# A change to a kernel

A Trainium2 kernel in raw Bass. Each change is traced through the code before it is run; then its result is given, and at the end why.

## The inputs

From the reference program:

~~~python
kernel_name = 'mk_conv_attn_hybrid_d2_conv_nhwc384_r4_f24f1f'
~~~

The reference program's inputs, by name, type and shape:

~~~text
x: float32 [32, 16, 16, 96]
L0_conv_w_qkv: float32 [96, 288]
L0_conv_b_qkv: float32 [288]
L0_conv_w_proj: float32 [96, 96]
L0_conv_b_proj: float32 [96]
L1_attn_qkv_w: float32 [96, 288]
L1_attn_qkv_b: float32 [288]
L1_attn_proj_w: float32 [96, 96]
L1_attn_proj_b: float32 [96]
L1_attn_lambda_k1: float32 [12, 8]
L1_attn_lambda_v1: float32 [12, 8]
L1_attn_lambda_k2: float32 [12, 8]
L1_attn_lambda_v2: float32 [12, 8]
L1_ffn_gate_w: float32 [96, 4]
L1_ffn_gate_b: float32 [4]
L1_ffn_w1: float32 [4, 96, 384]
L1_ffn_b1: float32 [4, 384]
L1_ffn_w2: float32 [4, 384, 96]
L1_ffn_b2: float32 [4, 96]
~~~

## The kernel

This version passes the check below. Parts that the changes do not touch are left out, as marked.

~~~python
from contextlib import ExitStack
import math
import numpy as np
# ... lines 4 to 9 stand in the diff
ACT = mybir.ActivationFunctionType
AX = mybir.AxisListType
B, HI, WI, C = 32, 16, 16, 96
WS = 8
NH, HD = 12, 8
T = WS * WS
TP = 2 * T
IM = 2
NB = B // IM
NI = HI * WI // TP
NP = IM * NI
N = IM * HI * WI
NIT = HI * WI
NW = N // T
NWI = NIT // T
HP = NH // 2
PARTS = 3
SLOTS = 6
KROWS = 2 * SLOTS * HD
MROWS = 2 * NH
# ... lines 30 to 33 left out
NE, HID = 4, 4 * C
CH = HID // 128
FT = 512
NFT = NB * N // FT
FP = FT // TP
NPA = NB * NP
VW = 32
def build(nc, x, w0, b0, wp0, bp0, w1a, b1a, wp1, bp1, lk1, lv1, lk2, lv2, gw, gb, ew1, eb1, ew2, eb2, out):
    with ExitStack() as ctx:
        def sb(name, shape, dt=F32):
            return ctx.enter_context(nc.sbuf_tensor(name, shape, dt))
        def sem(name):
            return ctx.enter_context(nc.semaphore(name))
        ident = sb("ident", [128, 128])
        group_mean = sb("group_mean", [C, C])
        head_of = sb("head_of", [C, NH])
        head_rows = sb("head_rows", [NH, C])
# ... lines 51 to 56 left out
        lower = sb("lower", [128, NE, NE])
        minus_half = sb("minus_half", [128, NP])
        ln_eps = sb("ln_eps", [128, NP])
        wqkv0 = sb("wqkv0", [C + 1, 3 * C])
# ... lines 61 to 66 stand in the diff
        wproj1 = sb("wproj1", [C, C])
        bproj1 = sb("bproj1", [C + 1, C])
        gate_w = sb("gate_w", [C + 1, NE])
        up_w = sb("up_w", [C + 1, NE, HID])
        down_w = sb("down_w", [128, NE, CH, C])
        down_b = sb("down_b", [C, NE])
        lam_in = sb("lam_in", [NH, 4, HD])
        lam_prod = sb("lam_prod", [NH, 2, HD])
        lam_sum = sb("lam_sum", [NH, 2])
        lam_exp = sb("lam_exp", [NH, 2])
        lam_dif = sb("lam_dif", [NH, 1])
        lam_keep = sb("lam_keep", [NH, 1])
        lam_col = sb("lam_col", [C, 1])
        t2_all = sb("t2_all", [128, NPA, C])
        h2T_all = sb("h2T_all", [C + 1, NB * N])
        scores = sb("scores", [128, NPA, NE])
# ... lines 83 to 99 left out
        q_packed = [sb1(f"q_packed{u}", [KROWS + MROWS, HP, N], BF16) for u in range(2)]
        k_packed = sb1("k_packed", [KROWS, HP, N], BF16)
        k_split = [sb1(f"k_split{u}", [KROWS + MROWS, HP, NW, 2, T], BF16) for u in range(2)]
        v_heads = [sb1(f"v_heads{u}", [128, NW, HP, VW]) for u in range(2)]
        neg_max = sb1("neg_max", [128, NH])
        neg_max_parts = sb1("neg_max_parts", [128, MROWS], BF16)
        probs = [sb1(f"probs{p}", [128, HP, TP]) for p in range(2)]
        o_sb = sb1("o_sb", [C, IM, 2 * NIT])
        o_rden = sb1("o_rden", [128, NI * NH])
        o_norm = sb1("o_norm", [128, NP * NH, HD])
# ... lines 110 to 131 left out
        g_shift = sb("g_shift", [128, NPA, NE])
        g_exp = sb("g_exp", [128, NPA, NE])
        g_sum = sb("g_sum", [128, NPA])
        g_rsum = sb("g_rsum", [128, NPA])
        g_prob = sb("g_prob", [128, NPA, NE])
        g_above = sb("g_above", [128, NPA, NE, NE])
        g_equal = sb("g_equal", [128, NPA, NE, NE])
        g_rank = sb("g_rank", [128, NPA * NE])
# ... lines 140 to 146 stand in the diff
        mix_dram = nc.dram_tensor("mix_dram", [NPA, NE, 128], F32, kind="Internal").ap()
        parts_dram = nc.dram_tensor("parts_dram", [2, 2, PARTS, C, N], BF16, kind="Internal").ap()
        ps = ctx.enter_context(nc.psum_tensor("ps", [128, 8, 512], F32))
# ... lines 150 to 155 left out
        v_ps = ps[:, FRONT, 0:NW * HP * HD].rearrange("p (w a d) -> p w a d", w=NW, d=HD)
        s_ps = ps[:, S_BANKS:S_BANKS + 2, 0:HP * T].rearrange("p b (h s) -> p b h s", s=T)
        pT_ps = ps[:, P_BANKS:P_BANKS + 2, 0:3 * TP]
        max_ps = ps[KROWS:KROWS + MROWS, P_BANKS, 3 * TP:3 * TP + TP // 2].bitcast(BF16)
        o_ps = ps[0:C, OUT_B, :]
        oT1_ps = ps[:, TAIL_A, 0:NI * NH * 16].rearrange("p (h d) -> p h d", d=16)
# ... lines 162 to 170 left out
        gate_ps = ps[:, TAIL_B, 0:NP * NE].rearrange("p (q e) -> p q e", q=NP)
        up_ps = [ps[:, n, :] for n in range(4)]
        down_ps = [ps[0:C, 4 + n, :] for n in range(2)]
# ... lines 174 to 176 left out
        experts_loaded = sem("experts_loaded")
# ... lines 178 to 181 left out
        mix_loaded = [sem(f"mix_loaded{u}") for u in range(2)]
# ... lines 183 to 185 left out
        consts_ready = sem("consts_ready")
# ... lines 187 to 193 left out
        lam_col_ready = sem("lam_col_ready")
        lam_col_copied = sem("lam_col_copied")
# ... lines 196 to 201 stand in the diff
        gn_stats_ready = sem("gn_stats_ready")
        gmean_ready = sem("gmean_ready")
# ... lines 204 to 268 left out
        h2T_kept = sem("h2T_kept")
        gate_ready = sem("gate_ready")
        gate_copied = sem("gate_copied")
        g_step = sem("g_step")
        g_shift_ready = sem("g_shift_ready")
        g_exp_ready = sem("g_exp_ready")
# ... lines 275 to 282 stand in the diff
        out_ready = sem("out_ready")
        blk = ctx.enter_context(nc.Block())
# ... lines 285 to 288 left out
        def is_first(t):
            return isinstance(t, int) and t == 0
        def after(k, u, n):
            return k + (u + n) // 2, (u + n) % 2
        def schedule(eng, iteration):
            def one(b):
                iteration(b // 2, b % 2, b + 2 < NB, b + 1 < NB, b < NB, 1 <= b <= NB, b >= 2)
            for b in range(2):
                one(b)
            with eng.Fori(1, NB // 2 - 1) as k:
                for u in range(2):
                    iteration(k, u, True, True, True, True, True)
            for b in range(NB - 2, NB + 2):
                one(b)
        @blk.sync
        def _(sp):
            def load(dst, src, s):
                sp.dma_start(dst, src).then_inc(s, 16)
            def load_block(dst, k, u, s):
                for im in range(IM):
                    for wr in range(NI):
                        for wc in range(2):
                            src = x[bass.ds(IM * (2 * k + u) + im, 1), wr * WS:(wr + 1) * WS, wc * WS:(wc + 1) * WS, :]
                            load(dst[wc * T:(wc + 1) * T, im * NI + wr, :], src.rearrange("b i j c -> (b i) j c"), s)
            def pack(k, u):
                n = nth(k, u)
                for s, part3 in enumerate((q_part3, k_part3)):
                    if s == 1:
                        if not is_first(k):
                            sp.wait_ge(shifted_ready, NP * (n - 2))
                        if not (is_first(k) and u == 0):
                            sp.wait_ge(k_split_ready, n - 1)
                    sp.wait_ge(part3, n)
                    sp.dma_start(parts_dram[u, s, :, :, :].rearrange("a c n -> c a n"), parts[s][:, :, :])\
                        .then_inc(parts_stored, 16)
                sp.wait_ge(parts_stored, 32 * n)
                half = SLOTS * HD
                for s, dst in enumerate((q_packed[u], k_packed)):
                    for part, slot, count in ((0, 0, 3), (1, 3, 2), (2, 5, 1)):
                        for odd in range(2):
                            src = parts_dram[u, s, :, odd * C // 2:(odd + 1) * C // 2, :]\
                                .rearrange("a (d h) n -> a d (h n)", d=HD)
                            src = src[part:part + 1].broadcast_to([count, HD, HP * N]) if s == 0 else src[0:count]
                            at = odd * half + slot * HD
                            load(dst[at:at + count * HD, :, :].rearrange("p h n -> p (h n)"), src, packed_loaded)
            load_block(x_in[0], 0, 0, x_loaded[0])
            load(wqkv0[0:C, :], w0, weights_loaded)
            load(wqkv0[C:C + 1, :], b0.rearrange("(a n) -> a n", a=1), weights_loaded)
            load_block(x_in[1], 0, 1, x_loaded[1])
            load(wproj0[0:C, :], wp0, weights_loaded)
            load(wproj0[C:C + 1, :], bp0.rearrange("(a n) -> a n", a=1), weights_loaded)
            load(wqkv1[0:C, :], w1a, weights_loaded)
            load(wqkv1[C:C + 1, :], b1a.rearrange("(a n) -> a n", a=1), weights_loaded)
            load(wproj1[:, :], wp1, weights_loaded)
            for n, a in enumerate((lk1, lv1, lk2, lv2)):
# ... lines 344 to 349 stand in the diff
            load(up_w[0:C, :, :], ew1.rearrange("e c n -> c e n"), experts_loaded)
            load(up_w[C:C + 1, :, :], eb1.rearrange("(a e) n -> a e n", a=1), experts_loaded)
            load(down_w[:, :, :, :].rearrange("p e c n -> p (e c) n"),
                 ew2.rearrange("e (c p) n -> p (e c) n", p=128), experts_loaded)
            sp.dma_start(down_b[:, :], eb2.rearrange("e n -> n e"), allow_slow_non_contiguous=True)\
                .then_inc(experts_loaded, 16)
            def fetch(k, u):
                met(sp)
                sp.wait_ge(x_kept, nth(k, u) - 2)
                sp.wait_ge(xT_ready, nth(k, u) - 2)
# ... lines 360 to 363 left out
            with sp.Fori(1, NB // 2 - 1) as k:
# ... lines 365 to 367 left out
            pack(NB // 2 - 1, 0)
            pack(NB // 2 - 1, 1)
            sp.wait_ge(mixT_copied, 1)
            mix_v = mix_dram.rearrange("(b t) e n -> (t e) b n", b=2)
            sp.dma_start(mix_v, mixT[:, :, :]).then_inc(mix_stored, 16)
            sp.wait_ge(mix_stored, 16)
            def load_mix(t, u):
                src = mix_dram[bass.ds(t * FP, FP), :, :].rearrange("(a t) e n -> a (t e n)", a=1)
                load(mix_rows[u][:, :, :, :].rearrange("p t e n -> p (t e n)"), src.broadcast_to([C, FP * NE * 128]),
                     mix_loaded[u])
            def store(k, u):
                sp.wait_ge(out_ready, nth(k, u))
                for im in range(2):
                    for wc in range(2):
                        for wr in range(2):
                            dst = out[bass.ds(2 * (2 * k + u) + im, 1), wr * WS:(wr + 1) * WS,
                                      wc * WS:(wc + 1) * WS, :]
                            sp.dma_start(dst.rearrange("b i j c -> (b i) j c"),
                                         out_sb[u][wc * T:(wc + 1) * T, im * NI + wr, :]).then_inc(out_stored[u], 16)
            load_mix(0, 0)
            load_mix(1, 1)
            for u in range(2):
                sp.wait_ge(scaled_step, 7 * (u + 1))
                load_mix(2 + u, u)
                store(0, u)
            with sp.Fori(1, NFT // 2 - 1) as k:
                for u in range(2):
                    sp.wait_ge(scaled_step, 7 * nth(k, u))
                    load_mix(2 * k + u + 2, u)
                    store(k, u)
            for u in range(2):
                store(NFT // 2 - 1, u)
            for u in range(2):
                sp.wait_ge(out_stored[u], 16 * 8 * (NFT // 2))
        @blk.gpsimd
        def _(pool):
# ... lines 404 to 409 left out
            pool.iota(offsets[:, :], pattern=[[-1, C]], base=0, channel_multiplier=1).then_inc(pool_const, 1)
# ... lines 411 to 414 left out
            def keep(t, view, pattern, base, mult, n):
                pool.affine_select(out=view, in_=view, compare_op=ALU.is_ge, fill=0.0, base=base,
                                   pattern=pattern, channel_multiplier=mult).then_inc(pool_const, 1)
            pool.affine_select(out=ident[:, :], in_=ident[:, :], compare_op=ALU.not_equal, fill=1.0, base=0,
                               pattern=[[-1, 128]], channel_multiplier=1).then_inc(pool_const, 1)
# ... lines 420 to 422 left out
            keep(head_of, head_of[:, :], [[-HD, NH]], 0, 1, 0)
            keep(head_rows, head_rows[:, :], [[1, C]], 0, -HD, 0)
            keep(block, blocks, [[-HD, NH], [0, HD]], 0, 1, 0)
            keep(lower, lower[:, :, :], [[1, NE], [-1, NE]], -1, 0, 0)
            keep(pair_rows, pair_rows[:, 0:1], [[0, 1]], KROWS // 2 - 1, -1, 0)
            keep(pair_rows, pair_rows[:, 1:2], [[0, 1]], -KROWS // 2, 1, 0)
            pool.wait_ge(pool_const, 18)
            keep(group_mean, groups, [[GC, C // GC], [0, GC]], GC - 1, -1, 0)
            keep(head_of, head_of[:, :], [[HD, NH]], HD - 1, -1, 0)
            keep(head_rows, head_rows[:, :], [[-1, C]], HD - 1, HD, 0)
            keep(block, blocks, [[HD, NH], [0, HD]], HD - 1, -1, 0)
            pool.wait_ge(pool_const, 22)
            pool.memset(xh[0][C:C + 1, :], 1.0).then_inc(consts_ready, 1)
            pool.memset(xh[1][C:C + 1, :], 1.0).then_inc(consts_ready, 1)
            pool.memset(oT_sb[C:C + 1, :], 1.0).then_inc(consts_ready, 1)
# ... lines 438 to 456 stand in the diff
                    .then_inc(gn_rstd_ready, 1)
            def third_part(k, u, s):
                pool.wait_ge((q_part2, k_part2)[s], nth(k, u))
                pool.tensor_tensor(parts[s][:, 2, :], rest[s][:, :], parts[s][:, 1, :], ALU.subtract)\
                    .then_inc((q_part3, k_part3)[s], 1)
            def ln_rstd(k, u, mv, var, rstd, mv_ready, var_ready, rstd_ready):
                pool.wait_ge(mv_ready, nth(k, u))
                pool.tensor_tensor(var[:, :], mv[:, :, 1], ln_eps[:, :], ALU.add).then_inc(var_ready, 1)
                pool.wait_ge(var_ready, nth(k, u))
                pool.tensor_tensor(rstd[:, :], var[:, :], minus_half[:, :], ALU.pow).then_inc(rstd_ready, 1)
            def iteration(k, u, norm, project, attend, tail_a, tail_b):
# ... lines 468 to 476 left out
                if tail_b:
                    kb, ub = after(k, u, -2)
                    pool.wait_ge(h2T_copied, nth(kb, ub))
                    pool.tensor_copy(h2T_all[0:C, bass.ds((2 * kb + ub) * N, N)], h2T[0:C, :]).then_inc(h2T_kept, 1)
            gn_rstd_of(0, 0)
# ... lines 482 to 488 stand in the diff
                pe.wait_ge(x_loaded[u], 16 * 2 * NP * (k + 1))
                pe.wait_ge(v_copied, 2 * (nth(k, u) - 1))
                for p in range(NP):
                    last = pe.transpose(xT_ps[:, p * TP:(p + 1) * TP], x_in[u][:, p, :], ident[:, :])
# ... lines 493 to 505 left out
            def v_proj(k, u, half):
# ... lines 507 to 510 left out
                for w in range(half * NWI, (half + 1) * NWI):
                    for odd in range(2):
                        last = pe.matmul(v_ps[odd * T:(odd + 1) * T, w, :, :], xh[u][:, w * T:(w + 1) * T],
                                         wv[:, :, odd, :], start=True, stop=True)
                last.then_inc(v_ready, 1)
            def scores_of(k, u, p):
# ... lines 517 to 521 left out
                for w2 in range(2):
                    w = 2 * p + w2
                    for hp in range(HP):
                        last = pe.matmul(s_ps[w2 * T:(w2 + 1) * T, hp // 3, 2 * (hp % 3):2 * (hp % 3) + 2, :],
                                         q_packed[u][0:KROWS, hp, w * T:(w + 1) * T],
                                         k_split[u][0:KROWS, hp, w, :, :], start=True, stop=True)
# ... lines 528 to 587 left out
            def kv(k, u, im):
                pe.wait_ge(h1T_copied, nth(k, u))
                if im:
                    pe.wait_ge(gate_copied, nth(k, u) - 1)
# ... lines 592 to 622 left out
            def gate(k, u):
                pe.wait_ge(h2T_copied, nth(k, u))
                for p in range(NP):
                    last = pe.matmul(gate_ps[:, p, :], h2T[:, p * TP:(p + 1) * TP], gate_w[:, :],
                                     start=True, stop=True)
                last.then_inc(gate_ready, 1)
            def iteration(k, u, norm, project, attend, tail_a, tail_b):
                n, j, a, b = after(k, u, 2), after(k, u, 1), after(k, u, -1), after(k, u, -2)
                def when(there, step, *args):
                    if there:
                        step(*args)
# ... lines 634 to 668 left out
                when(tail_a, kv, *a, 1)
            pe.wait_ge(pool_const, 22)
            x_transpose(0, 0)
# ... lines 672 to 678 stand in the diff
            k_proj(0, 0)
            pe.wait_ge(lam_keep_ready, 1)
            pe.matmul(ps[0:C, TAIL_B, 0:1], head_rows[:, :], lam_keep[:, :], start=True, stop=True)\
# ... lines 682 to 684 left out
            x_transpose(0, 1)
            gmean(0, 1)
# ... lines 687 to 707 stand in the diff
                    pe.wait_ge(out_ready, t)
                for p in range(FP):
                    last = pe.transpose(final_ps[:, p, :], y_acc[u][:, p * TP:(p + 1) * TP], ident[0:C, 0:C])
                last.then_inc(final_ready, 1)
            def mix_transpose():
                pe.wait_ge(g_mix_ready, 1)
                for b in range(2):
                    last = pe.transpose(mixT_ps[:, b, :], g_mix[:, b * 128:(b + 1) * 128], ident[:, :])
# ... lines 716 to 738 stand in the diff
            def copy_xT(k, u):
                act.wait_ge(xT_ready, nth(k, u))
                act.wait_ge(xh_ready, nth(k, u) - 1)
                act.activation(xT[:, :], xT_ps, ACT.Copy).then_inc(xT_copied, 1)
            def first_part(k, u, s):
                act.wait_ge((q_ready, k_ready)[s], nth(k, u))
                act.wait_ge(parts_stored, 32 * (nth(k, u) - 1))
                act.activation(parts[s][:, 0, :], qk_ps, ACT.Copy).then_inc((q_part1, k_part1)[s], 1)
            def second_part(k, u, s):
                act.wait_ge((q_rest, k_rest)[s], nth(k, u))
                act.activation(parts[s][:, 1, :], rest[s][:, :], ACT.Copy).then_inc((q_part2, k_part2)[s], 1)
            def copy_v(k, u, half):
                act.wait_ge(v_ready, 2 * (2 * k + u) + half + 1)
                if not is_first(k):
                    act.wait_ge(pv_done, NP * (nth(k, u) - 2))
                ws = slice(half * NWI, (half + 1) * NWI)
                for odd in range(2):
                    last = act.activation(v_heads[u][odd * T:(odd + 1) * T, ws, :, odd * 16:odd * 16 + HD],
                                          v_ps[odd * T:(odd + 1) * T, ws, :, :], ACT.Copy)
                last.then_inc(v_copied, 1)
            def pack_max(k, u, p):
                act.wait_ge(max_ready, NP * (2 * k + u) + p + 1)
                act.activation(q_packed[u][KROWS:KROWS + MROWS, :, p * TP:(p + 1) * TP],
                               max_ps.unsqueeze(1).broadcast_to([MROWS, HP, TP]), ACT.Copy).then_inc(max_packed, 1)
            def exp_probs(k, u, p):
                done = NP * (2 * k + u) + p
                act.wait_ge(shifted_ready, done + 1)
                if not (is_first(k) and u == 0 and p < 2):
# ... lines 767 to 769 left out
            def copy_o(k, u, im):
                done = IM * (2 * k + u) + im
                act.wait_ge(pv_done, NI * (done + 1))
                if not (is_first(k) and u == 0):
                    act.wait_ge(oT1_ready, done - 1)
                act.activation(o_sb[:, im, :], o_ps, ACT.Copy).then_inc(o_copied, 1)
            def copy_oT(k, u):
                act.wait_ge(oT2_ready, nth(k, u))
                act.wait_ge(y0_ready, nth(k, u) - 1)
                act.activation(oT_sb[0:C, :], oT2_ps, ACT.Copy).then_inc(oT_copied, 1)
            def copy_h1T(k, u):
                act.wait_ge(h1T_ready, nth(k, u))
                if not is_first(k):
                    act.wait_ge(y1_ready, nth(k, u) - 2)
                act.activation(h1T[u][0:C, :], h1T_ps, ACT.Copy).then_inc(h1T_copied, 1)
            def keep_x(k, u):
# ... lines 786 to 788 left out
                act.activation(x_res[u][:, :, :], x_in[u][:, :, :], ACT.Copy).then_inc(x_kept, 1)
# ... lines 790 to 796 left out
            def copy_aproj(k, u):
                act.wait_ge(aproj_ready, nth(k, u))
                act.wait_ge(fold_ready, nth(k, u) - 1)
                act.activation(attn_proj[:, :, :], aproj_ps, ACT.Copy).then_inc(aproj_copied, 1)
            def copy_h2T(k, u):
                act.wait_ge(h2T_ready, nth(k, u))
                act.wait_ge(gate_ready, nth(k, u) - 1)
                act.wait_ge(h2T_kept, nth(k, u) - 1)
                act.activation(h2T[0:C, :], h2T_ps, ACT.Copy).then_inc(h2T_copied, 1)
            def iteration(k, u, norm, project, attend, tail_a, tail_b):
                n, j, a, b = after(k, u, 2), after(k, u, 1), after(k, u, -1), after(k, u, -2)
                def when(there, step, *args):
                    if there:
                        step(*args)
# ... lines 811 to 843 left out
            act.activation(wq1T[:, :], ps[0:C, TAIL_A, 0:C + 1], ACT.Copy, scale=SCALE).then_inc(wq1T_copied, 1)
# ... lines 845 to 847 left out
            keep_x(0, 0)
            copy_xT(0, 1)
# ... lines 850 to 864 stand in the diff
                dve.wait_ge(xT_copied, nth(k, u))
                for im in range(IM):
# ... lines 867 to 873 left out
            def gn_spread_of(k, u):
# ... lines 875 to 877 left out
                dve.tensor_tensor(gn_dif[:, :], gn_mv[:, :, 0], gn_mean[:, :], ALU.subtract).then_inc(gn_dif_ready, 1)
                dve.wait_ge(gn_dif_ready, nth(k, u))
                dve.tensor_tensor(gn_sq[:, :], gn_dif[:, :], gn_dif[:, :], ALU.mult).then_inc(gn_sq_ready, 1)
                dve.wait_ge(gn_sq_ready, nth(k, u))
                dve.tensor_tensor(gn_spread[:, :], gn_sq[:, :], gn_mv[:, :, 1], ALU.add).then_inc(spread_ready, 1)
            def gn_var_of(k, u):
                dve.wait_ge(gvar_ready, nth(k, u))
                dve.tensor_scalar(gn_var[:, :], gvar_ps, GN_EPS, None, ALU.add).then_inc(gn_var_ready, 1)
            def gn_apply(k, u):
                dve.wait_ge(gn_rstd_ready, nth(k, u))
                if not is_first(k):
                    dve.wait_ge(v_ready, 2 * (nth(k, u) - 2))
                for im in range(IM):
                    cols = slice(im * NIT, (im + 1) * NIT)
                    last = dve.tensor_scalar(xh[u][0:C, cols], xT[:, cols], gn_mean[:, im:im + 1],
                                             gn_rstd[:, im:im + 1], ALU.subtract, ALU.mult)
                last.then_inc(xh_ready, 1)
            def rest_of(k, u, s):
                dve.wait_ge((q_part1, k_part1)[s], nth(k, u))
                dve.wait_ge((q_part3, k_part3)[s], nth(k, u) - 1)
                dve.tensor_tensor(rest[s][:, :], qk_ps, parts[s][:, 0, :], ALU.subtract)\
                    .then_inc((q_rest, k_rest)[s], 1)
            def split_keys(k, u):
                dve.wait_ge(packed_loaded, 16 * 12 * nth(k, u))
                if not is_first(k):
                    dve.wait_ge(shifted_ready, NP * (nth(k, u) - 2))
                src = k_packed[:, :, :].rearrange("p h (w s) -> p (h w) s", s=T)
                dst = k_split[u][0:KROWS, :, :, :, :].rearrange("p h w b s -> p (h w) b s")
                for odd in range(2):
                    last = dve.tensor_scalar(dst[:, :, odd, :], src, pair_rows[:, odd:odd + 1], None, ALU.mult)
                last.then_inc(k_split_ready, 1)
            def maxima(k, u, p):
# ... lines 910 to 915 left out
                dve.tensor_copy(neg_max_parts[:, 0:NH], neg_max[:, :]).then_inc(max_part1, 1)
# ... lines 917 to 928 left out
            def residual1(k, u):
                dve.wait_ge(y0_ready, nth(k, u))
                dve.wait_ge(x_kept, nth(k, u))
                dve.tensor_tensor(t1[u][:, :, :], y0_ps, x_res[u][:, :, :], ALU.add).then_inc(t1_ready, 1)
# ... lines 933 to 961 left out
            def mask_attn(k, u):
                dve.wait_ge(attn_ready, nth(k, u))
                dve.wait_ge(aproj_ready, nth(k, u) - 1)
                dve.tensor_tensor(attn_sb[:, :, :], attn_ps, attn_mask[:, :].unsqueeze(1).broadcast_to([C, IM, C]),
                                  ALU.mult).then_inc(attn_masked, 1)
            def copy_fold(k, u):
                dve.wait_ge(fold_ready, nth(k, u))
                dve.wait_ge(y1_ready, nth(k, u) - 1)
                dve.tensor_tensor(fold_w[:, :, :], fold_ps, bproj1[:, :].unsqueeze(1).broadcast_to([C + 1, IM, C]),
                                  ALU.add).then_inc(fold_copied, 1)
            def residual2(k, u):
                pair = (2 * k + u) * NP
                dve.wait_ge(y1_ready, nth(k, u))
                dve.tensor_tensor(t2_all[:, bass.ds(pair, NP), :], y1_ps, t1[u][:, :, :], ALU.add).then_inc(t2_ready, 1)
# ... lines 976 to 985 left out
            def norm2(k, u):
# ... lines 987 to 989 left out
                for p in range(NP):
                    last = dve.tensor_scalar(h2[:, p, :],
                                             t2_all[:, bass.ds(pair + p, 1), :].rearrange("p a c -> p (a c)"),
                                             ln2_mv[:, p, 0:1], ln2_rstd[:, p:p + 1], ALU.subtract, ALU.mult)
                last.then_inc(h2_ready, 1)
            def copy_gate(k, u):
                dve.wait_ge(gate_ready, nth(k, u))
                dve.tensor_copy(scores[:, bass.ds((2 * k + u) * NP, NP), :], gate_ps).then_inc(gate_copied, 1)
            def iteration(k, u, norm, project, attend, tail_a, tail_b):
                n, j, a, b = after(k, u, 2), after(k, u, 1), after(k, u, -1), after(k, u, -2)
                def when(there, step, *args):
                    if there:
                        step(*args)
# ... lines 1003 to 1030 left out
            for u in range(2):
                for odd in range(2):
                    last = dve.memset(v_heads[u][odd * T:(odd + 1) * T, :, :, odd * 16 + HD:odd * 16 + HD + 1], 1.0)
                last.then_inc(zeros_set, 1)
            dve.wait_ge(pool_const, 22)
# ... lines 1036 to 1042 stand in the diff
            for s in range(2):
                last = dve.tensor_copy(wqk0[:, s, :].rearrange("p (b d a) -> p b d a", b=2, d=HD),
                                       wqkv0[:, s * C:(s + 1) * C].rearrange("p (a b d) -> p b d a", b=2, d=HD))
# ... lines 1046 to 1050 left out
            dve.tensor_tensor(offsets_sq[:, :], offsets_f[:, :], offsets_f[:, :], ALU.mult).then_inc(offs_sq_ready, 1)
            dve.wait_ge(weights_loaded, 16 * 14)
            dve.tensor_tensor(lam_prod[:, :, :], lam_in[:, 0:4:2, :], lam_in[:, 1:4:2, :], ALU.mult)\
                .then_inc(setup_step, 1)
            dve.wait_ge(setup_step, 4)
            dve.tensor_reduce(lam_sum[:, :], lam_prod[:, :, :], AX.X, ALU.add).then_inc(lam_sums, 1)
            dve.wait_ge(lam_exps, 1)
            dve.tensor_tensor(lam_dif[:, :], lam_exp[:, 1:2], lam_exp[:, 0:1], ALU.subtract).then_inc(setup_step, 1)
            dve.wait_ge(setup_step, 5)
            dve.tensor_scalar(lam_keep[:, :], lam_dif[:, :], 1.0 - LAMBDA_INIT, None, ALU.add)\
# ... lines 1061 to 1065 left out
            dve.scalar_tensor_tensor(attn_mask[:, :], gauss[:, :], lam_col[:, 0:1], block[:, :], ALU.mult, ALU.mult)\
                .then_inc(setup_step, 1)
            dve.wait_ge(setup_step, 6)
            gn_stats_of(0, 1)
# ... lines 1070 to 1076 stand in the diff
            def link(ins):
                steps[0] += 1
                ins.then_inc(g_step, 1)
                dve.wait_ge(g_step, steps[0])
            def over_experts(v):
                return v.unsqueeze(2).broadcast_to([128, NPA, NE])
            dve.wait_ge(gate_copied, NB)
            link(dve.tensor_reduce(g_max[:, :], scores[:, :, :], AX.X, ALU.max))
            dve.tensor_tensor(g_shift[:, :, :], scores[:, :, :], over_experts(g_max[:, :]), ALU.subtract)\
                .then_inc(g_shift_ready, 1)
            dve.wait_ge(g_exp_ready, 1)
            link(dve.tensor_reduce(g_sum[:, :], g_exp[:, :, :], AX.X, ALU.add))
            link(dve.reciprocal(g_rsum[:, :], g_sum[:, :]))
            link(dve.tensor_tensor(g_prob[:, :, :], g_exp[:, :, :], over_experts(g_rsum[:, :]), ALU.mult))
            others = g_prob[:, :, :].unsqueeze(2).broadcast_to([128, NPA, NE, NE])
            own = g_prob[:, :, :].unsqueeze(3).broadcast_to([128, NPA, NE, NE])
# ... lines 1093 to 1096 left out
            low = lower[:, :, :].rearrange("p a b -> p (a b)").unsqueeze(1).broadcast_to([128, NPA, NE * NE])
            link(dve.tensor_tensor(ge, ge, low, ALU.mult))
            link(dve.tensor_tensor(ga, ga, ge, ALU.add))
            link(dve.tensor_reduce(g_rank[:, :], g_above[:, :, :, :].rearrange("p n a b -> p (n a) b"), AX.X, ALU.add))
            probs_flat = g_prob[:, :, :].rearrange("p n e -> p (n e)")
            link(dve.scalar_tensor_tensor(g_mix[:, :], g_rank[:, :], 1.5, probs_flat, ALU.is_lt, ALU.mult))
            mix3 = g_mix[:, :].rearrange("p (n e) -> p n e", e=NE)
            link(dve.tensor_reduce(g_sum[:, :], mix3, AX.X, ALU.add))
            link(dve.tensor_scalar(g_sum[:, :], g_sum[:, :], 1e-9, None, ALU.add))
            link(dve.reciprocal(g_rsum[:, :], g_sum[:, :]))
            dve.tensor_tensor(mix3, mix3, over_experts(g_rsum[:, :]), ALU.mult).then_inc(g_mix_ready, 1)
# ... lines 1108 to 1145 stand in the diff
        'L1_attn_lambda_v2', 'L1_ffn_gate_w', 'L1_ffn_gate_b', 'L1_ffn_w1', 'L1_ffn_b1', 'L1_ffn_w2', 'L1_ffn_b2']
_OUT = ((B, HI, WI, C), 'float32')
def kernel(**inputs):
# ... lines 1149 to 1160 left out
~~~

## The check

Each version is built for the chip and then run in the instruction-level simulator with its race detector on. The run must end, and the outputs must be finite and agree with the reference within bounds. A version can fail by a data race, a semaphore race, a deadlock, NaN or inf, wrong values, a read of memory that it has not written, or a refusal by the build. The simulator fills memory that was never written with NaN and refuses most reads of bytes that still belong to an earlier tile. The race detector takes semaphore waits and drains, with what follows from them, as order. Queue order serves between TensorE's matmuls and transposes, except in the row-tile case below; on another engine it does not order a compute instruction's write after an earlier compute instruction's read, whatever the distance. It also counts as data races, when nothing orders them, two engines on one PSUM bank and 32-partition quadrant, reads included; two matmuls from different row tiles of one tiling mode into one bank and quadrant; and two Pool instructions in which different Q7 cores both read or both write the same 16 partitions, the cores being counted from each operand's start partition. A wait on an engine's compute instruction covers its earlier compute instructions. Most reads of SBUF or PSUM bytes last written under another tensor's name are refused, padding included.

## Change 1, to the kernel above

~~~diff
--- before.py
+++ after.py
@@ -4,6 +4,7 @@
 import concourse.bass as bass
 from concourse import mybir
 F32 = mybir.dt.float32
+F32R = mybir.dt.float32r
 I32 = mybir.dt.int32
 BF16 = mybir.dt.bfloat16
 ALU = mybir.AluOpType
@@ -61,6 +62,7 @@
         wqk0 = sb("wqk0", [C + 1, 2, C])
         ident_b = sb("ident_b", [128, 128], BF16)
         pair_rows = sb("pair_rows", [KROWS, 2])
+        head_keys = sb("head_keys", [MROWS, HP, 2, T], BF16)
         wproj0 = sb("wproj0", [C + 1, C])
         wqkv1 = sb("wqkv1", [C + 1, 3 * C])
         wq1T = sb("wq1T", [C, C + 1])
@@ -140,7 +142,11 @@
         g_mix = sb("g_mix", [128, NPA * NE])
         mixT = sb("mixT", [128, 2, 128])
         mix_rows = [sb(f"mix_rows{u}", [C, FP, NE, 128]) for u in range(2)]
+        up_parts = [sb(f"up_part{n}", [C + 1, NE, HID], F32R) for n in range(2)]
+        down_parts = [sb(f"down_part{n}", [128, NE, CH, C], F32R) for n in range(2)]
+        in_parts = [[sb(f"in_part{n}_{u}", [C + 1, FT], F32R) for n in range(2)] for u in range(2)]
         hidden = [sb(f"hidden{n}", [128, FT]) for n in range(4)]
+        hidden_parts = [[sb(f"hidden_part{p}_{n}", [128, FT], F32R) for p in range(2)] for n in range(4)]
         y_scaled = sb("y_scaled", [C, FT])
         y_acc = [sb(f"y_acc{u}", [C, FT]) for u in range(2)]
         out_sb = [sb(f"out_sb{u}", [128, FP, C]) for u in range(2)]
@@ -196,6 +202,8 @@
         wq1T_copied = sem("wq1T_copied")
         wqk0_ready = sem("wqk0_ready")
         kpad_step = sem("kpad_step")
+        kpad_loaded = sem("kpad_loaded")
+        h2T_ones = sem("h2T_ones")
         xT_ready = sem("xT_ready")
         xT_copied = sem("xT_copied")
         gn_stat_step = sem("gn_stat_step")
@@ -275,8 +283,14 @@
         g_mix_ready = sem("g_mix_ready")
         mixT_ready = sem("mixT_ready")
         mixT_copied = sem("mixT_copied")
+        weight_part1 = sem("weight_part1")
+        weight_part2 = sem("weight_part2")
+        in_part1 = sem("in_part1")
+        in_part2 = sem("in_part2")
         up_ready = sem("up_ready")
-        gelu_ready = sem("gelu_ready")
+        hidden_ready = sem("hidden_ready")
+        hidden_part1 = sem("hidden_part1")
+        hidden_part2 = sem("hidden_part2")
         down_done = sem("down_done")
         scaled_step = sem("scaled_step")
         final_ready = sem("final_ready")
@@ -344,6 +358,12 @@
                 load(lam_in[:, n, :], a, weights_loaded)
             load(gate_w[0:C, :], gw, weights_loaded)
             load(gate_w[C:C + 1, :], gb.rearrange("(a n) -> a n", a=1), weights_loaded)
+            sp.wait_ge(kpad_step, 3)
+            for u in range(2):
+                for hp in range(HP):
+                    one = head_keys[:, hp, :, :].rearrange("p b s -> p (b s)").unsqueeze(1)
+                    load(k_split[u][KROWS:KROWS + MROWS, hp, :, :, :].rearrange("p w b s -> p w (b s)"),
+                         one.broadcast_to([MROWS, NW, 2 * T]), kpad_loaded)
             sp.wait_ge(zeros_set, 3)
             load(bproj1[C:C + 1, :], bp1.rearrange("(a n) -> a n", a=1), weights_loaded)
             pack(0, 0)
@@ -438,19 +458,12 @@
             pool.memset(h1T[0][C:C + 1, :], 1.0).then_inc(consts_ready, 1)
             pool.memset(h1T[1][C:C + 1, :], 1.0).then_inc(consts_ready, 1)
             pool.memset(h2T[C:C + 1, :], 1.0).then_inc(consts_ready, 1)
-            for u in range(2):
-                rows = k_split[u][KROWS:KROWS + MROWS, :, :, :, :].rearrange("p a w b s -> p a w (b s)")
-                pool.memset(rows, 0.0).then_inc(kpad_step, 1)
+            pool.memset(head_keys[:, :, :, :], 0.0).then_inc(kpad_step, 1)
             for part in range(2):
-                pool.wait_ge(kpad_step, 2 * (part + 1))
-                for u in range(2):
-                    for hp in range(HP):
-                        one = k_split[u][KROWS:KROWS + MROWS, hp, :, :, :]
-                        last = pool.affine_select(out=one, in_=one, compare_op=ALU.not_equal, fill=1.0,
-                                                  base=-2 * hp - part * NH, pattern=[[0, NW], [-1, 2], [0, T]],
-                                                  channel_multiplier=1)
-                    last.then_inc(kpad_step, 1)
-            pool.memset(h2T_all[C:C + 1, :], 1.0).then_inc(consts_ready, 1)
+                pool.wait_ge(kpad_step, part + 1)
+                pool.affine_select(out=head_keys[:, :, :, :], in_=head_keys[:, :, :, :], compare_op=ALU.not_equal,
+                                   fill=1.0, base=-part * NH, pattern=[[-2, HP], [-1, 2], [0, T]],
+                                   channel_multiplier=1).then_inc(kpad_step, 1)
             def gn_rstd_of(k, u):
                 pool.wait_ge(gn_var_ready, nth(k, u))
                 pool.tensor_tensor(gn_rstd[:, :], gn_var[:, :], minus_half[0:C, 0:IM], ALU.pow)\
@@ -482,7 +495,27 @@
             third_part(0, 0, 0)
             third_part(0, 0, 1)
             gn_rstd_of(0, 1)
+            pool.memset(h2T_all[C:C + 1, :], 1.0).then_inc(h2T_ones, 1)
             schedule(pool, iteration)
+            pool.wait_ge(experts_loaded, 16 * 4)
+            pool.wait_ge(h2T_kept, NB)
+            pool.wait_ge(gate_copied, NB)
+            for n, (w, w_parts) in enumerate(((up_w, up_parts), (down_w, down_parts))):
+                w, first, second = [v[:].rearrange(("p e n -> p (e n)", "p e c n -> p (e c n)")[n])
+                                    for v in (w, *w_parts)]
+                pool.tensor_copy(first, w).then_inc(weight_part1, 1)
+                pool.wait_ge(weight_part1, n + 1)
+                pool.tensor_tensor(second, w, first.bitcast(F32), ALU.subtract).then_inc(weight_part2, 1)
+            def input_parts(t, u):
+                first, second = in_parts[u]
+                pool.wait_ge(in_part1, t + 1)
+                pool.tensor_tensor(second[:, :], h2T_all[:, bass.ds(t * FT, FT)], first[:, :].bitcast(F32),
+                                   ALU.subtract).then_inc(in_part2, 1)
+            input_parts(0, 0)
+            input_parts(1, 1)
+            with pool.Fori(1, NFT // 2) as k:
+                for u in range(2):
+                    input_parts(2 * k + u, u)
         @blk.tensor
         def _(pe):
             def x_transpose(k, u):
@@ -672,7 +705,7 @@
             gmean(0, 0)
             gvar(0, 0)
             pe.wait_ge(weights_loaded, 16 * 14)
-            pe.wait_ge(consts_ready, 7)
+            pe.wait_ge(consts_ready, 6)
             pe.wait_ge(wqk0_ready, 1)
             pe.transpose(ps[0:C, TAIL_A, 0:C + 1], wqkv1[:, 0:C], ident[0:C + 1, 0:C + 1]).then_inc(wq1T_ready, 1)
             q_proj(0, 0)
@@ -687,21 +720,28 @@
             gvar(0, 1)
             pe.wait_ge(wq1T_copied, 1)
             pe.wait_ge(lam_col_copied, 1)
+            pe.wait_ge(kpad_loaded, 16 * 2 * HP)
             schedule(pe, iteration)
-            def up(t, n):
+            def product(out, w_parts, x_parts, start, stop):
+                pe.matmul(out, w_parts[0], x_parts[0], start=start, stop=False)
+                pe.matmul(out, w_parts[1], x_parts[0], start=False, stop=False)
+                return pe.matmul(out, w_parts[0], x_parts[1], start=False, stop=stop)
+            def up(t, u, n):
                 e, c = n // CH, n % CH
+                if n == 0:
+                    pe.wait_ge(in_part2, t + 1)
                 if n >= 4 or not is_first(t):
-                    pe.wait_ge(gelu_ready, t * NE * CH + n - 3)
-                pe.matmul(up_ps[n % 4], up_w[:, e, c * 128:(c + 1) * 128], h2T_all[:, bass.ds(t * FT, FT)],
-                          start=True, stop=True).then_inc(up_ready, 1)
+                    pe.wait_ge(hidden_part1, t * NE * CH + n - 3)
+                product(up_ps[n % 4], [w[:, e, c * 128:(c + 1) * 128] for w in up_parts],
+                        [h[:, :] for h in in_parts[u]], True, True).then_inc(up_ready, 1)
             def down(t, n):
                 e, c = n // CH, n % CH
-                pe.wait_ge(gelu_ready, t * NE * CH + n + 1)
+                pe.wait_ge(hidden_part2, t * NE * CH + n + 1)
                 if c == 0 and (e >= 2 or not is_first(t)):
                     step = (1, 2, 4, 6)[(e + 2) % 4]
                     pe.wait_ge(scaled_step, 7 * t + step - (7 if e < 2 else 0))
-                pe.matmul(down_ps[e % 2], down_w[:, e, c, :], hidden[n % 4][:, :], start=c == 0, stop=c == CH - 1)\
-                    .then_inc(down_done, 1)
+                product(down_ps[e % 2], [w[:, e, c, :] for w in down_parts], [h[:, :] for h in hidden_parts[n % 4]],
+                        c == 0, c == CH - 1).then_inc(down_done, 1)
             def final(t, u):
                 pe.wait_ge(scaled_step, 7 * (t + 1))
                 if not is_first(t):
@@ -716,23 +756,24 @@
                 last.then_inc(mixT_ready, 1)
             def tile(t, u, first):
                 for n in range(NE * CH):
-                    up(t, n)
+                    up(t, u, n)
+                    if n == 2 and first:
+                        mix_transpose()
                     if n >= 2:
                         down(t, n - 2)
-                    if n == 5 and first:
-                        mix_transpose()
-                    elif n == 5:
+                    elif not first:
+                        down(t - 1, n - 2 + NE * CH)
+                    if n == 5 and not first:
                         final(t - 1, 1 - u)
-                down(t, NE * CH - 2)
-                down(t, NE * CH - 1)
-            pe.wait_ge(experts_loaded, 16 * 4)
-            pe.wait_ge(h2T_kept, NB)
+            pe.wait_ge(weight_part2, 2)
             pe.wait_ge(gate_copied, NB)
             tile(0, 0, True)
             tile(1, 1, False)
             with pe.Fori(1, NFT // 2) as k:
                 for u in range(2):
                     tile(2 * k + u, u, False)
+            down(NFT - 1, NE * CH - 2)
+            down(NFT - 1, NE * CH - 1)
             final(NFT - 1, 1)
         @blk.scalar
         def _(act):
@@ -850,15 +891,30 @@
             schedule(act, iteration)
             act.wait_ge(g_shift_ready, 1)
             act.activation(g_exp[:, :, :], g_shift[:, :, :], ACT.Exp).then_inc(g_exp_ready, 1)
-            def gelus(t):
+            def input_part(t, u):
+                if not (isinstance(t, int) and t < 2):
+                    act.wait_ge(up_ready, (t - 1) * NE * CH)
+                act.activation(in_parts[u][0][:, :], h2T_all[:, bass.ds(t * FT, FT)], ACT.Copy).then_inc(in_part1, 1)
+            def tile(t, u):
                 for n in range(NE * CH):
                     act.wait_ge(up_ready, t * NE * CH + n + 1)
                     if n >= 4 or not is_first(t):
                         act.wait_ge(down_done, t * NE * CH + n - 3)
-                    act.activation(hidden[n % 4][:, :], up_ps[n % 4], ACT.Gelu).then_inc(gelu_ready, 1)
-            gelus(0)
-            with act.Fori(1, NFT) as t:
-                gelus(t)
+                    act.activation(hidden[n % 4][:, :], up_ps[n % 4], ACT.Gelu).then_inc(hidden_ready, 1)
+                    act.activation(hidden_parts[n % 4][0][:, :], up_ps[n % 4], ACT.Gelu).then_inc(hidden_part1, 1)
+                    if n == 3 and not (isinstance(t, int) and (t == 0 or t == NFT - 1)):
+                        input_part(t + 1, 1 - u)
+            act.wait_ge(h2T_kept, NB)
+            act.wait_ge(h2T_ones, 1)
+            input_part(0, 0)
+            input_part(1, 1)
+            tile(0, 0)
+            tile(1, 1)
+            with act.Fori(1, NFT // 2 - 1) as k:
+                for u in range(2):
+                    tile(2 * k + u, u)
+            tile(NFT - 2, 0)
+            tile(NFT - 1, 1)
         @blk.vector
         def _(dve):
             def gn_stats_of(k, u):
@@ -1036,7 +1092,7 @@
             gn_stats_of(0, 0)
             gn_spread_of(0, 0)
             gn_var_of(0, 0)
-            dve.wait_ge(consts_ready, 7)
+            dve.wait_ge(consts_ready, 6)
             gn_apply(0, 0)
             dve.tensor_copy(ident_b[:, :], ident[:, :])
             dve.wait_ge(weights_loaded, 16 * 14)
@@ -1070,7 +1126,6 @@
             gn_spread_of(0, 1)
             gn_var_of(0, 1)
             gn_apply(0, 1)
-            dve.wait_ge(kpad_step, 6)
             split_keys(0, 0)
             schedule(dve, iteration)
             steps = [0]
@@ -1108,38 +1163,48 @@
             dve.wait_ge(mixT_ready, 1)
             dve.tensor_copy(mixT[:, :, :], mixT_ps).then_inc(mixT_copied, 1)
             dve.wait_ge(experts_loaded, 16 * 4)
-            def mix_tile(t, k, u):
+            def mix_expert(t, k, u, e):
                 acc = y_acc[u][:, :].rearrange("p (t n) -> p t n", n=TP)
                 scaled = y_scaled[:, :].rearrange("p (t n) -> p t n", n=TP)
-                dve.wait_ge(mix_loaded[u], 16 * (k + 1))
-                step = 0
-                for e in range(NE):
-                    dve.wait_ge(down_done, (t * NE + e + 1) * CH)
-                    if e == 0 and (not isinstance(t, int) or t >= 2):
-                        dve.wait_ge(final_ready, t - 1)
-                    dve.scalar_tensor_tensor(acc if e == 0 else scaled,
-                                             down_ps[e % 2].rearrange("p (t n) -> p t n", n=TP), down_b[:, e:e + 1],
-                                             mix_rows[u][:, :, e, :], ALU.add, ALU.mult).then_inc(scaled_step, 1)
-                    step += 1
-                    if e:
-                        dve.wait_ge(scaled_step, 7 * t + step)
-                        dve.tensor_tensor(acc, acc, scaled, ALU.add).then_inc(scaled_step, 1)
-                        step += 1
-                        dve.wait_ge(scaled_step, 7 * t + step)
+                if e == 0:
+                    dve.wait_ge(mix_loaded[u], 16 * (k + 1))
+                dve.wait_ge(down_done, (t * NE + e + 1) * CH)
+                if e == 0 and (not isinstance(t, int) or t >= 2):
+                    dve.wait_ge(final_ready, t - 1)
+                dve.scalar_tensor_tensor(acc if e == 0 else scaled,
+                                         down_ps[e % 2].rearrange("p (t n) -> p t n", n=TP), down_b[:, e:e + 1],
+                                         mix_rows[u][:, :, e, :], ALU.add, ALU.mult).then_inc(scaled_step, 1)
+                if e:
+                    dve.wait_ge(scaled_step, 7 * t + 2 * e)
+                    dve.tensor_tensor(acc, acc, scaled, ALU.add).then_inc(scaled_step, 1)
+                    dve.wait_ge(scaled_step, 7 * t + 2 * e + 1)
             def finish_tile(t, k, u):
                 dve.wait_ge(final_ready, t + 1)
                 if not isinstance(t, int) or t >= 2:
                     dve.wait_ge(out_stored[u], 16 * 8 * k)
                 dve.tensor_tensor(out_sb[u][:, :, :], final_ps, t2_all[:, bass.ds(t * FP, FP), :], ALU.add)\
                     .then_inc(out_ready, 1)
-            mix_tile(0, 0, 0)
-            finish_tile(0, 0, 0)
-            mix_tile(1, 0, 1)
+            def tile(t, k, u, first):
+                for n in range(NE * CH):
+                    dve.wait_ge(hidden_part1, t * NE * CH + n + 1)
+                    dve.wait_ge(hidden_ready, t * NE * CH + n + 1)
+                    if n >= 4 or not is_first(t):
+                        dve.wait_ge(down_done, t * NE * CH + n - 3)
+                    dve.tensor_tensor(hidden_parts[n % 4][1][:, :], hidden[n % 4][:, :],
+                                      hidden_parts[n % 4][0][:, :].bitcast(F32), ALU.subtract)\
+                        .then_inc(hidden_part2, 1)
+                    if n % CH == 1 and n > 1:
+                        mix_expert(t, k, u, n // CH - 1)
+                    elif n == 1 and not first:
+                        mix_expert(t - 1, k - 1 + u, 1 - u, NE - 1)
+                    if n == 8 and not first:
+                        finish_tile(t - 1, k - 1 + u, 1 - u)
+            tile(0, 0, 0, True)
+            tile(1, 0, 1, False)
             with dve.Fori(1, NFT // 2) as k:
-                finish_tile(2 * k - 1, k - 1, 1)
-                mix_tile(2 * k, k, 0)
-                finish_tile(2 * k, k, 0)
-                mix_tile(2 * k + 1, k, 1)
+                for u in range(2):
+                    tile(2 * k + u, k, u, False)
+            mix_expert(NFT - 1, NFT // 2 - 1, 1, NE - 1)
             finish_tile(NFT - 1, NFT // 2 - 1, 1)
 _INS = ['x', 'L0_conv_w_qkv', 'L0_conv_b_qkv', 'L0_conv_w_proj', 'L0_conv_b_proj', 'L1_attn_qkv_w', 'L1_attn_qkv_b',
         'L1_attn_proj_w', 'L1_attn_proj_b', 'L1_attn_lambda_k1', 'L1_attn_lambda_v1', 'L1_attn_lambda_k2',
~~~

### Trace

**Step 1. The hunks.**
- Names: dtype `F32R`; `head_keys` [24,6,2,64] bf16; `up_parts`, `down_parts`, `in_parts`, `hidden_parts` in F32R.
- Semaphores: `kpad_loaded`, `h2T_ones`, `weight_part1/2`, `in_part1/2`, `hidden_ready`, `hidden_part1/2`; `gelu_ready` goes.
- SP: waits for `kpad_step` 3, then 12 DMAs fill rows 96..119 of `k_split`.
- Pool: builds `head_keys`; moves the `h2T_all` ones row; makes weight and input parts after `schedule`.
- PE: three products per old matmul; `consts_ready` 6; waits for `kpad_loaded`; `down` is skewed across tiles; `mix_transpose` moves to n=2.
- ACT: `input_part`, and two Gelus per chunk.
- DVE: the `kpad_step` wait goes; `tile` mixes hidden parts, `mix_expert` and `finish_tile`.

**Step 2. Space.** Growth per partition: 12288 (up) + 9216 (down) + 8192 (in) + 16384 (hidden parts) + 1536 = 47616 bytes. The lines that define `sb1` are left out, so no exact total can be formed. Printed sizes put the persistent tensors near 80 KB, the `sb1` group near 105 KB and the old late group near 48 KB. Their plain sum exceeds the usable 208 KiB or so, so the passing code must overlay the late group on `sb1`. The late group becomes about 94 KB, still below the `sb1` group.

**Step 3. If the late tensors reuse `sb1` bytes, are their first writes ordered?** Pool writes `up_parts` only after `h2T_kept` NB and `gate_copied` NB. The final gate copy follows the last gate matmul, which follows the last `copy_h2T`. ACT writes `in_parts` after `g_shift_ready`, which DVE gives after `gate_copied` NB. PE waits for both `weight_part2` and `gate_copied`. The ends of the omitted iteration bodies are not visible; the printed waits cover the chain.

**Step 4. Key padding.** The memset raises `kpad_step` to 1, the selects wait for 1 and 2, and the end is 3, which SP awaits. A one lands at p = 2hp + b + 12·part, as the old per-`hp` base gave. The source `[24,1,128]` broadcast to `[24,8,128]` matches `p w (b s)` with NW=8. Twelve DMAs give 192 = `16 * 2 * HP`, and PE awaits all of it before `schedule`. DVE's `split_keys` touches rows 0..95 only, so its removed wait guarded none of the bytes it accesses; `pair_rows` comes under `pool_const` 22. Pool reaches `kpad_step` 3 without needing SP, so the later `bproj1` load cannot be stuck.

**Step 5. Ones rows.** Six consts memsets remain (xh twice, oT_sb, h1T twice, h2T), matching 6. The moved memset starts at partition 96, so by the counting rule core 0 writes partitions 96..111. Can a later 128-partition Pool write from core 6 meet it unordered? `gn_rstd_of` and `third_part` stay on 0..95. The first `ln_rstd` needs `mv_ready` from block 0's tail in iteration 1. DVE will by then have run `gn_apply` for block 2, which waited for a Pool `gn_rstd` issued after the memset. A wait on an engine's compute instruction covers its earlier compute instructions, so that pair is ordered. ACT awaits `h2T_ones`, and Pool's own read of the row comes after its `h2T_kept` wait.

**Step 6. Weight and input parts.** Pool waits for `weight_part1` before it reads `first`. Both operands start at partition 0, so the cores agree. `input_part(t)` waits for `up_ready >= 12(t-1)`, i.e. all ups of tile t-2, the previous readers of `in_parts[u]`. Those ups had awaited `in_part2`, so Pool's read of `first` is finished too. ACT produces 0 and 1, then tile 1 makes 2, loop tiles 2..13 make 3..14, tile 14 makes 15, and tile 15 makes none. Pool consumes 0, 1 and 2..15: sixteen each.

**Step 7. Hidden ring.** `up(t,n)` reuses bank n%4 after `hidden_part1 >= 12t+n-3`. That is the second Gelu of chunk n-4, which covers the first. ACT rewrites `hidden[n%4]` after `down_done >= 12t+n-3`; that `down` awaited `hidden_part2`, so DVE's read is over. DVE has the same `down_done` wait before rewriting part 1. At t=1, n=0 the value is 9, i.e. down(0,8), issued before up(1,0).

**Step 8. Accumulation.** `product` starts only at c==0 and continues with `start=False`. Up uses banks 0..3 and down banks 4..5, so no start clears the other group. The three terms omit only second×second. All matmul operands come from F32R-writing instructions, and readers use `bitcast(F32)`. The Trainium skill gives no mantissa width for float32r; two parts should leave a small error.

**Step 9. Does the first tile deadlock?** DVE waits for `mixT_ready` before its first hidden part. PE issues up 0, 1, 2, then `mix_transpose`, then down(0,0). Those ups need only `in_part2`, so the transpose is reached. Its bank is left out; the former position, between live up and down banks, points to bank 6 or 7.

**Step 10. Mixing.** `mix_expert` runs at n=4, 7, 10 with e=0, 1, 2, and e=3 at n=1 of the next tile. At n=4 it needs `down_done` 12t+3, so down(t,2), fed by parts 0..2, already made. Steps are 1; 2,3; 4,5; 6,7, matching `2 * e` and `(1, 2, 4, 6)`. down(t,3) awaits 7(t-1)+6, given at DVE n=1. `final(t-1)` at PE n=5 needs 7t, also given at n=1. `finish_tile` at n=8 follows it. `y_acc` reuse waits for `final_ready >= t-1`.

**Step 11. Tails and SP.** For u=0 the previous tile is (k-1, 1), for u=1 it is (k, 0), as `k - 1 + u` gives. SP reloads `mix_rows` after 7(t+1), i.e. after e=3. The last tile's downs 10 and 11, `mix_expert` e=3, `final` and `finish_tile` all appear after the loops, with 16 stores awaited.

**Step 12. Weighing.** No fault is found. The riskiest new accesses are Pool's writes into reused bytes, closed by `pool.wait_ge(gate_copied, NB)`, and the hidden ring, closed by `act.wait_ge(down_done, t * NE * CH + n - 3)`. What remains uncertain is the unprinted space total and builder rules for F32R. The forecast is a pass.

Verdict before the run: it passes the check (chance of passing: 82 in 100).

### Result

The version passed the check.

## Why change 1 passed

A near version deadlocked:

~~~text
DeadlockException: Deadlock detected!
simulate(): machine quiescent with 43 timeline(s) still parked — deadlock:
  core 0 I-2497: parked on SemWait { wait: SyncWait { sync_type: semaphore, id: 214, ant_name: Some("hidden_part2"), wait_mode: sem_ge_imm, wait_value: Some(1), wait_reg: None }, receive_overhead_ns: 29 }
  core 0 I-2518: parked on Dev
~~~

From that version to this one (the hunks that bear on the fault; 3 others are left out):

~~~diff
--- before.py
+++ after.py
@@ -761,11 +758,11 @@
                 for n in range(NE * CH):
                     up(t, u, n)
+                    if n == 2 and first:
+                        mix_transpose()
                     if n >= 2:
                         down(t, n - 2)
                     elif not first:
                         down(t - 1, n - 2 + NE * CH)
-                    if n == 5 and first:
-                        mix_transpose()
-                    elif n == 5:
+                    if n == 5 and not first:
                         final(t - 1, 1 - u)
             pe.wait_ge(weight_part2, 2)
~~~

The likeliest break is the start of the expert phase. DVE executes `dve.wait_ge(mixT_ready, 1)` before `tile(0, 0, 0, True)`, so `hidden_part2` stays 0 until PE has issued `mix_transpose()`. PE's `down(0, 0)` needs `pe.wait_ge(hidden_part2, ...)` at 1. In this version PE issues `up` for n = 0, 1, 2, then `if n == 2 and first: mix_transpose()`, and only then `down(0, 0)`. Those three ups wait for no hidden part, because `n >= 4 or not is_first(t)` is false, so the transpose is reached and DVE goes on.

The near version called `mix_transpose()` at n == 5, after `down(0, 0)` to `down(0, 3)`. Its message shows an instruction parked on `hidden_part2` with `wait_value: Some(1)`, the value of `down(0, 0)`. DVE is likely the other party, at `mixT_ready`, though the cut message does not name it. The rule comes from the code: PE's queue is in order, so a wait in it holds the transpose behind it.

The making of the input parts' `first` on ACT is not in this cycle. ACT's `act.wait_ge(up_ready, (t - 1) * NE * CH)` keeps the ups of tile t-2 ahead of the rewrite of `in_parts[u]`: at t = 2 it is 12, all of tile 0.

On a chip. No chip run of this version is shown, and a pass in the simulator leaves that open.

The trace in hindsight. The forecast was right. Step 9 decided it, with the cycle and the order that breaks it. Step 2 is false in "Printed sizes put" the `sb1` group "near 105 KB": the printed `sb1` shapes add up to 67264 bytes per partition, the rest being left out, so "must overlay" and "still below the `sb1` group" were guesses. The growth of 47616 bytes recounts correctly. Step 8 is false in "`product` starts only at c==0": that holds for `down`, while `up` passes `True` for `start` at every chunk, which is harmless because each chunk is its own group. Step 3 rests on that guess and on omitted bodies, step 5 on omitted iteration bodies, step 9 on an unseen transpose bank. The counts 192, 9, 12(t-1), 7(t-1)+6 and the sixteen input parts recount correctly. The pass settles the space doubt, the builder's acceptance of F32R and, for the checker, the accuracy of two parts.

To carry over. When a pipeline is re-skewed so that one engine's in-order stream waits on a second engine, list what the second engine awaits before its first increment, and check that the first engine issues all of its own part in that, directly or through other engines, ahead of its wait in the first tile.
